# A change to a kernel

A Trainium2 kernel in raw Bass. Each change is traced through the code before it is run; then its result is given, and at the end why.

## The inputs

From the reference program:

~~~python
kernel_name = 'mk_seq_preln_d1_jaxref_r8_f4f777'
_drawn_inputs = setup_inputs
def setup_inputs(seed: int=0):
    np.random.seed(seed)
    _w = jnp.asarray
    def _L0_attn_setup():
        import jax, jax.numpy as jnp
        import numpy as np
        import math
        D = 128
        H = 16
        HEAD_D = D // H
        T = 256
        B = 4
        key = jax.random.key(seed)
        k1, k2, k3 = jax.random.split(key, 3)
        x = jax.random.normal(k1, (B, T, D), dtype=jnp.float32)
        w_attn = jax.random.normal(k2, (D, D + 2 * HEAD_D), dtype=jnp.float32) * (1.0 / math.sqrt(D))
        w_proj = jax.random.normal(k3, (D, D), dtype=jnp.float32) * (1.0 / math.sqrt(D))
        return {'x': x, 'w_attn': w_attn, 'w_proj': w_proj}
    _L0_attn_in = _L0_attn_setup()
    def _L0_ffn_setup():
        import jax, jax.numpy as jnp
        import numpy as np
        DIM = 128
        HEADS = 8
        NUM_EXPERTS = 8192
        NUM_KEYS = 32
        DIM_KEY = 64
        TOPK = 16
        def _rmsnorm(v, g):
            scale = jnp.sqrt(jnp.asarray(v.shape[-1], v.dtype))
            n = jnp.maximum(jnp.linalg.norm(v, axis=-1, keepdims=True), 1e-12)
            return v / n * g * scale
        key = jax.random.key(seed)
        ks = jax.random.split(key, 6)
        B, N = (2, 64)
        x = jax.random.normal(ks[0], (B, N, DIM), dtype=jnp.float32)
        gamma = jnp.ones((DIM,), dtype=jnp.float32)
        wq = jax.random.normal(ks[1], (2 * HEADS * DIM_KEY, DIM), dtype=jnp.float32) * 0.02
        keys = jax.random.normal(ks[2], (HEADS, NUM_KEYS, 2, DIM_KEY), dtype=jnp.float32) * 0.02
        table_down = jax.random.normal(ks[3], (NUM_EXPERTS, DIM), dtype=jnp.float32) * 0.02
        table_up = jax.random.normal(ks[4], (NUM_EXPERTS, DIM), dtype=jnp.float32) * 0.02
        return {'x': x, 'gamma': gamma, 'wq': wq, 'keys': keys, 'table_down': table_down, 'table_up': table_up}
    _L0_ffn_in = _L0_ffn_setup()
    _d = {'L0_attn_x': _L0_attn_in['x'], 'L0_attn_w_attn': _L0_attn_in['w_attn'], 'L0_attn_w_proj': _L0_attn_in['w_proj'], 'L0_ffn_gamma': _L0_ffn_in['gamma'], 'L0_ffn_wq': _L0_ffn_in['wq'], 'L0_ffn_keys': _L0_ffn_in['keys'], 'L0_ffn_table_down': _L0_ffn_in['table_down'], 'L0_ffn_table_up': _L0_ffn_in['table_up']}
    _x0 = _d['L0_attn_x']
    _d['L0_attn_x'] = jax.random.normal(jax.random.fold_in(jax.random.key(seed), 1), (16, 256, 128), dtype=_x0.dtype)
    del _x0
    return _d
def setup_inputs(seed=0):
    import zlib
    import numpy as np
    out = dict(_drawn_inputs(seed))
    spreads = {'L0_ffn_gamma': (1.0, 0.6)}
    factors = {'L0_ffn_wq': 8.0, 'L0_ffn_keys': 8.0, 'L0_ffn_table_down': 8.0, 'L0_ffn_table_up': 8.0}
    for name, (base, spread) in spreads.items():
        noise = np.random.default_rng([zlib.crc32(name.encode()), seed]).standard_normal(out[name].shape)
        drawn = base * np.exp(spread * noise) if base else spread * noise
        out[name] = jnp.asarray(drawn.astype(out[name].dtype))
    for name, factor in factors.items():
        out[name] = (out[name] * factor).astype(out[name].dtype)
    return out
~~~

## The kernel

This version passes the check below. Parts that the changes do not touch are left out, as marked.

~~~python
import concourse.bass as bass
from concourse import mybir
from contextlib import ExitStack
FP32 = mybir.dt.float32
BF16 = mybir.dt.bfloat16
FP16 = mybir.dt.float16
ALU = mybir.AluOpType
ACT = mybir.ActivationFunctionType
AX = mybir.AxisListType
P = 128
BATCHES, T, D = 16, 256, 128
TILES = T // P
H, HD = 16, 8
FH, KEYS, DK = 8, 32, 64
EXPERTS = KEYS * KEYS
CH = EXPERTS // P
TOPK = 16
LISTS = 2 * FH
LN_EPS = 1e-5
MASKED = -float(2 ** 100)
LOWEST = -3.0e38
SIM_PEAK = float(2 ** 15)
Q_PIECE = (0, 0, 0, 1, 1, 2)
K_PIECE = (0, 1, 2, 0, 1, 0)
STACK = len(Q_PIECE) * HD
PAIR_BLOCKS = ((0, 1, 16), (1, 1, 8), (2, 2, 5), (4, 4, 3), (8, 8, 1))
PAIRS = sum(na * nb for _, na, nb in PAIR_BLOCKS)
BANK = 512
MAX_STEPS = 12
BUFS = 3
def later(batch):
    return not isinstance(batch, int) or batch > 0
def held(eng, value):
    return value if isinstance(value, int) else eng.to_reg(value)
def build(nc, x, w_attn, w_proj, gamma, wq, keys, down, up, consts, out):
    ctx = ExitStack()
    with ctx:
        def sb(name, shape, dt=FP32):
            return ctx.enter_context(nc.sbuf_tensor(name, shape, dt))
        raised = {}
        def signal(name, per_batch=1):
            sem = ctx.enter_context(nc.semaphore(name))
            raised[sem] = per_batch
            return sem
        def at(sem, batch, n):
            return batch * raised[sem] + n
        def every(sem, batch):
            return at(sem, batch, raised[sem])
        q_scratch = nc.dram_tensor("q_scratch", (P, 3, T), BF16, kind="Internal").ap()
        SEL = P + 2 * BANK + T
        ident = sb("ident", [P, P])
        cb = sb("cb", [P, SEL], BF16)
        ident_bf = cb[:, 0:P]
        mask_q = cb[:, P:P + BANK].rearrange("p (n k) -> p n k", k=P)
        mask_t = cb[:, P + BANK:P + 2 * BANK].rearrange("p (n k) -> p n k", k=P)
        ones_row = cb[0:1, P + 2 * BANK:SEL]
        ident_h = sb("ident_h", [P, P], FP16)
        sel = sb("sel", [P, EXPERTS], FP16)
        wa = sb("wa", [P, D + 2 * HD])
        wp = sb("wp", [P, D])
        gam = sb("gam", [P, 1])
# ... lines 62 to 73 left out
        qk_rest = sb("qk_rest", [P, 2 * T])
        v_next = sb("v_next", [P, TILES, HD])
        q_stack = sb("q_stack", [STACK + 1, H, T], BF16)
        k_stack = sb("k_stack", [STACK + 1, T], BF16)
        q_ahead = sb("q_ahead", [STACK, H, T], BF16)
        k_ahead = sb("k_ahead", [STACK, T], BF16)
        v_blocks = sb("v_blocks", [P, TILES, 4 * (32 + HD)])
        one_blocks = sb("one_blocks", [P, 4 * (32 + HD)])
        late_scores = sb("late_scores", [P, H, T], BF16)
        halves = [sb("halves", [P, H, TILES, P], BF16)]
# ... lines 84 to 107 left out
        pieces_t = sb("pieces_t", [P, TILES, FH, P], FP16)
        top = sb("top", [P, TILES, LISTS, TOPK])
        left = sb("left", [P, LISTS, KEYS])
        cand = sb("cand", [P, FH, PAIRS])
        cand_left = sb("cand_left", [P, FH, PAIRS])
        best = sb("best", [P, TILES, FH, TOPK])
        size = sb("size", [P, TILES, FH])
        cut = sb("cut", [P, TILES, FH])
        shifted = sb("shifted", [P, TILES, FH, TOPK])
        exps = sb("exps", [P, TILES, FH, TOPK])
        total = sb("total", [P, TILES, FH])
        log_total = sb("log_total", [P, TILES, FH])
        neg_lse = sb("neg_lse", [P, TILES, FH])
        prob = sb("prob", [P, TILES * FH, EXPERTS])
        acc = sb("acc", [P, TILES, EXPERTS])
        act_t = sb("act_t", [P, CH, T])
        gated_t = sb("gated_t", [P, CH, T])
        fin = sb("fin", [P, TILES, D])
        consts_f, wqs, keyt, wkey_sq, all_ones = [
            prob[:, :, :].rearrange("p a b -> p (a b)")[0:rows, end - width:end] for rows, width, end in (
                (P, SEL + EXPERTS, SEL + EXPERTS), (DK, LISTS * D, 6 * EXPERTS), (DK, LISTS * KEYS, 13 * BANK),
                (P, LISTS * KEYS, 14 * BANK), (P, P, 15 * BANK))]
        score = [ctx.enter_context(nc.psum_tensor(f"score{n}", [P, EXPERTS], FP32)) for n in range(BUFS)]
        att = [score[2][:, n * BANK:(n + 1) * BANK] for n in range(2)]
        misc = [ctx.enter_context(nc.psum_tensor(f"misc{n}", [P, BANK], FP32)) for n in range(2)]
        weights_in = signal("weights_in")
        wa_in = signal("wa_in")
        ident_in = signal("ident_in")
        consts_in = signal("consts_in")
        ones_in = signal("ones_in")
        setup_pool = signal("setup_pool", 5)
        setup_dve = signal("setup_dve")
        wkey_made = signal("wkey_made")
        wkey_read = signal("wkey_read")
        setup_done = signal("setup_done", 2)
        x_in = signal("x_in", 16)
        ln1_step = signal("ln1_step", 5)
        rstd1_made = signal("rstd1_made")
        x_centred = signal("x_centred")
        xhat_made = signal("xhat_made")
        xhat_tp = signal("xhat_tp")
        xhat_t_made = signal("xhat_t_made")
        qk_made = signal("qk_made")
        v_made = signal("v_made")
        qk_high = signal("qk_high")
        qk_rest_made = signal("qk_rest_made")
        qk_middle = signal("qk_middle")
# ... lines 155 to 158 left out
        ahead_in = signal("ahead_in", 16 * 2 * len(Q_PIECE))
        max_scores = signal("max_scores", MAX_STEPS)
        max_kept = signal("max_kept", MAX_STEPS)
        max_step = signal("max_step", 6)
        max_tp = signal("max_tp")
        max_t_made = signal("max_t_made")
        max_row_in = signal("max_row_in", 16)
        att_scores = signal("att_scores", MAX_STEPS)
        att_probs = signal("att_probs", MAX_STEPS)
        v_copied = signal("v_copied")
        av_made = signal("av_made")
# ... lines 170 to 189 left out
        KEY_STEPS = 3 * LISTS
        PAIR_STEPS = len(PAIR_BLOCKS) + 1 + 3 * FH + 1
# ... lines 192 to 199 left out
        prob_made = signal("prob_made", TILES * FH)
        prob_masked = signal("prob_masked", TILES * FH)
        acc_added = signal("acc_added", TILES * (FH - 1))
        late_added = signal("late_added", FH - 1)
# ... lines 204 to 211 left out
        def schedule(eng, prologue, iteration):
            prologue()
            iteration(0, d=False, f=True, a=True, m=True, p=True)
            with eng.Fori(1, BATCHES - 3) as i:
                iteration(i, d=True, f=True, a=True, m=True, p=True)
            iteration(BATCHES - 3, d=True, f=True, a=True, m=True, p=False)
            iteration(BATCHES - 2, d=True, f=True, a=True, m=False, p=False)
            iteration(BATCHES - 1, d=True, f=True, a=False, m=False, p=False)
            iteration(BATCHES, d=True, f=False, a=False, m=False, p=False)
        @block.sync
        def _(eng):
            x_v = x.rearrange("b (j p) d -> b p j d", p=P)
            out_v = out.rearrange("b (j p) d -> b p j d", p=P)
            def load_x(b):
                value = held(eng, at(xhat_made, b, 0))
                if later(b):
                    eng.wait_ge(setup_dve, 1)
                    eng.wait_ge(xhat_made, value)
                eng.dma_start(xin[:, :, :], x_v[b]).then_inc(x_in, 16)
            def load_residual(b):
                value = held(eng, at(x2_made, b, 0))
                if later(b):
                    eng.wait_ge(setup_dve, 1)
                    eng.wait_ge(x2_made, value)
                eng.dma_start(xres[:, :, :], x_v[b]).then_inc(xres_in, 16)
            def store_pieces(b):
                value = held(eng, every(qk_high, b))
                read = held(eng, at(stack_in, b, 0))
                eng.wait_ge(qk_high, value)
                eng.wait_ge(qk_middle, value)
                eng.wait_ge(qk_low, value)
                if later(b):
                    eng.wait_ge(stack_in, read)
                    eng.wait_ge(ahead_in, read)
                eng.dma_start(q_scratch, qk_piece[:, :, 0:T]).then_inc(scratch_in, 16)
            def look_ahead(b):
                used = held(eng, at(max_scores, b, 0))
                stored = held(eng, every(scratch_in, b))
                if later(b):
                    eng.wait_ge(max_scores, used)
                for c in range(len(K_PIECE)):
                    eng.dma_start(k_ahead[c * HD:(c + 1) * HD, :],
                                  qk_piece[D - 2 * HD:D - HD, K_PIECE[c], T:2 * T]).then_inc(ahead_in, 16)
                eng.wait_ge(scratch_in, stored)
                view = q_scratch.rearrange("(h d) s t -> s d h t", d=HD)
                for c in range(len(Q_PIECE)):
                    eng.dma_start(q_ahead[c * HD:(c + 1) * HD, :, :], view[Q_PIECE[c]]).then_inc(ahead_in, 16)
            def stack_pieces(b):
                used = held(eng, at(att_scores, b, 0))
                stored = held(eng, every(scratch_in, b))
                if later(b):
                    eng.wait_ge(att_scores, used)
                for c in range(len(K_PIECE)):
                    eng.dma_start(k_stack[c * HD:(c + 1) * HD, :],
                                  qk_piece[D - 2 * HD:D - HD, K_PIECE[c], T:2 * T]).then_inc(stack_in, 16)
                eng.wait_ge(scratch_in, stored)
                view = q_scratch.rearrange("(h d) s t -> s d h t", d=HD)
                for c in range(len(Q_PIECE)):
                    eng.dma_start(q_stack[c * HD:(c + 1) * HD, :, :], view[Q_PIECE[c]]).then_inc(stack_in, 16)
            def place_max_row(b):
                value = held(eng, every(max_t_made, b))
                used = held(eng, at(att_scores, b, 0))
                eng.wait_ge(max_t_made, value)
                if later(b):
                    eng.wait_ge(att_scores, used)
                row = q_stack[STACK:STACK + 1, :, :].rearrange("o h (j t) -> o (h j) t", t=P)
                eng.dma_start(row, max_t[:, :]).then_inc(max_row_in, 16)
            def store(b):
                value = held(eng, every(fin_made, b))
                eng.wait_ge(setup_dve, 1)
                eng.wait_ge(fin_made, value)
                eng.dma_start(out_v[b], fin[:, :, :]).then_inc(out_stored, 16)
            def prologue():
# ... lines 285 to 288 left out
                load_x(1)
                for dst, src in ((wp[:, :], w_proj), (gam[:, :], gamma), (wqs[:, :], wq.rearrange("k l d -> k (l d)")),
                                 (keyt[:, :], keys), (wdt[:, :], down),
                                 (wu[:, :, :], up.rearrange("(c p) d -> p c d", p=P))):
                    eng.dma_start(dst, src).then_inc(weights_in, 16)
                eng.wait_ge(setup_dve, 3)
                eng.dma_start(k_stack[STACK:STACK + 1, :], ones_row).then_inc(ones_in, 16)
# ... lines 296 to 323 left out
        def _(eng):
# ... lines 325 to 337 left out
            def qk_low_piece(b):
                eng.wait_ge(qk_middle, every(qk_middle, b))
                if later(b):
                    eng.wait_ge(stack_in, at(stack_in, b, 0))
                    eng.wait_ge(ahead_in, at(ahead_in, b, 0))
                    eng.wait_ge(scratch_in, at(scratch_in, b, 0))
                eng.tensor_tensor(qk_piece[:, 2, :], qk_rest[:, :], qk_piece[:, 1, :],
                                  ALU.subtract).then_inc(qk_low, 1)
# ... lines 346 to 358 left out
            def sim_low_piece(b, j):
                eng.wait_ge(sim_high, at(sim_high, b, j + 1))
                if later(b):
                    eng.wait_ge(piece_tp, at(piece_tp, b, 0))
                v = sim[:, j, :].rearrange("p (h k) -> p h k", h=FH)
                eng.tensor_tensor(pieces[:, j, :, 1, :], v, pieces[:, j, :, 0, :],
                                  ALU.subtract).then_inc(sim_low, 1)
            def add_head(b, j, h):
                eng.wait_ge(prob_masked, at(prob_masked, b, j * FH + h + 1))
                if h == 1:
                    if later(b):
                        eng.wait_ge(acc_tp, at(acc_tp, b, 0))
                    so_far = prob[:, j * FH, :]
                else:
                    eng.wait_ge(acc_added, at(acc_added, b, j * (FH - 1) + h - 1))
                    so_far = acc[:, j, :]
                eng.tensor_tensor(acc[:, j, :], so_far, prob[:, j * FH + h, :], ALU.add).then_inc(acc_added, 1)
            def prologue():
# ... lines 377 to 380 left out
                eng.wait_ge(setup_pool, 4)
                eng.memset(one_blocks[:, :].rearrange("p (m w) -> p m w", m=4)[:, :, 0:HD],
                           1.0).then_inc(setup_pool, 1)
                make_xhat(0)
# ... lines 385 to 416 left out
        def _(eng):
            def xhat_back(b):
                eng.wait_ge(xhat_tp, every(xhat_tp, b))
                if later(b):
                    eng.wait_ge(v_made, at(v_made, b, 0))
                eng.activation(xhat_t[:, :], misc[0][:, 0:T], ACT.Copy).then_inc(xhat_t_made, 1)
            def qk_high_piece(b):
                eng.wait_ge(qk_made, every(qk_made, b))
                if later(b):
                    eng.wait_ge(stack_in, at(stack_in, b, 0))
                    eng.wait_ge(ahead_in, at(ahead_in, b, 0))
                    eng.wait_ge(scratch_in, at(scratch_in, b, 0))
                eng.activation(qk_piece[:, 0, :], misc[1][:, :], ACT.Copy).then_inc(qk_high, 1)
            def qk_middle_piece(b):
                eng.wait_ge(qk_rest_made, every(qk_rest_made, b))
                eng.activation(qk_piece[:, 1, :], qk_rest[:, :], ACT.Copy).then_inc(qk_middle, 1)
            def v_back(b):
                eng.wait_ge(v_made, every(v_made, b))
                if later(b):
                    eng.wait_ge(v_copied, at(v_copied, b, 0))
                eng.activation(v_next[:, :, :], misc[0][:, 0:TILES * HD].rearrange("p (j e) -> p j e", e=HD),
                               ACT.Copy).then_inc(v_next_made, 1)
            def copy_v(b):
                if later(b):
                    eng.wait_ge(av_made, at(av_made, b, 0))
                else:
                    eng.wait_ge(setup_pool, 5)
                eng.wait_ge(v_next_made, every(v_next_made, b))
                eng.activation(v_blocks[:, :, :].rearrange("p j (m w) -> p j m w", m=4)[:, :, :, 0:HD],
                               v_next[:, :, :].unsqueeze(2).broadcast_to([P, TILES, 4, HD]),
                               ACT.Copy).then_inc(v_copied, 1)
            def max_scores_back(b, u):
                eng.wait_ge(max_scores, at(max_scores, b, u + 1))
                if u == 0 and later(b):
                    eng.wait_ge(max_step, at(max_step, b, 0))
                if u < 4:
                    dst = halves[0][:, 4 * u:4 * u + 4, 0, :]
                    src = att[u % 2][:, :].rearrange("p (h k) -> p h k", h=4)
                else:
                    dst = late_scores[:, 2 * (u - 4):2 * (u - 3), :].rearrange("p h k -> p (h k)")
                    src = att[u % 2][:, :]
                eng.activation(dst, src, ACT.Copy).then_inc(max_kept, 1)
            def max_back(b):
                eng.wait_ge(max_tp, every(max_tp, b))
                if later(b):
                    eng.wait_ge(max_row_in, at(max_row_in, b, 0))
                eng.activation(max_t[:, :], misc[0][0:H * TILES, 0:P], ACT.Copy).then_inc(max_t_made, 1)
            def att_exp(b, u):
                if u == 0 and later(b):
                    eng.wait_ge(av_made, at(av_made, b, 0))
                eng.wait_ge(att_scores, at(att_scores, b, u + 1))
                if u < 8:
                    dst = probs0[:, 2 * u:2 * u + 2, :].rearrange("p h t -> p (h t)")
                else:
                    dst = probs1[:, 4 * (u - 8):4 * (u - 7), :].rearrange("p h t -> p (h t)")
                eng.activation(dst, att[u % 2][:, :], ACT.Exp, scale=float(HD) ** -0.5).then_inc(att_probs, 1)
            def age_x2(b):
                eng.wait_ge(x2_copied, every(x2_copied, b))
                if later(b):
                    eng.wait_ge(fin_made, at(fin_made, b, 0))
                eng.activation(x2_aged[:, :, :], x2_kept[:, :, :], ACT.Copy).then_inc(x2_moved, 1)
            def copy_x2(b):
                eng.wait_ge(x2_made, every(x2_made, b))
                if later(b):
                    eng.wait_ge(x2_moved, at(x2_moved, b, 0))
                eng.activation(x2_kept[:, :, :], x2[:, :, :], ACT.Copy).then_inc(x2_copied, 1)
            def xn_back(b):
                eng.wait_ge(xn_tp, every(xn_tp, b))
                if later(b):
                    eng.wait_ge(hidden, at(hidden, b, 0))
                    eng.wait_ge(sim_made, at(sim_made, b, 0))
                eng.activation(xn_t[:, :], misc[0][:, 0:T], ACT.Copy).then_inc(xn_t_made, 1)
            def sim_back(b, j):
                eng.wait_ge(sim_made, at(sim_made, b, j + 1))
                if later(b):
                    eng.wait_ge(key_step, at(key_step, b, 0))
                    eng.wait_ge(sim_low, at(sim_low, b, 0))
                eng.activation(sim[:, j, :], misc[1 - j][:, :], ACT.Copy).then_inc(sim_kept, 1)
            def sim_high_piece(b, j):
                eng.wait_ge(sim_kept, at(sim_kept, b, j + 1))
                if later(b):
                    eng.wait_ge(piece_tp, at(piece_tp, b, 0))
                v = sim[:, j, :].rearrange("p (h k) -> p h k", h=FH)
                eng.activation(pieces[:, j, :, 0, :], v, ACT.Copy).then_inc(sim_high, 1)
            def pieces_back(b, j):
                eng.wait_ge(piece_tp, at(piece_tp, b, j + 1))
                if later(b):
                    eng.wait_ge(scores_made, at(scores_made, b, 0))
                eng.activation(pieces_t[:, j, :, :].rearrange("p h t -> p (h t)"),
                               misc[j][:, :].bitcast(FP16), ACT.Copy).then_inc(piece_t_made, 1)
            def activate(b, j):
                if j == 0:
                    eng.preload_act_table_set("gelu_and_others")
                eng.wait_ge(hidden, at(hidden, b, j + 1))
                if later(b):
                    eng.wait_ge(gated, at(gated, b - 1, j + 1))
                eng.activation(act_t[:, :, j * P:(j + 1) * P], score[j][:, :].rearrange("p (c t) -> p c t", t=P),
                               ACT.Gelu).then_inc(act_made, 1)
                if j == 1:
                    eng.preload_act_table_set("natural_log_exp_and_others")
            def best_exp(b, j):
                eng.wait_ge(shifted_made, at(shifted_made, b, j + 1))
                if not later(b):
                    eng.wait_ge(unit_step, 6)
                eng.activation(exps[:, j, :, :].rearrange("p h k -> p (h k)"),
                               shifted[:, j, :, :].rearrange("p h k -> p (h k)"), ACT.Exp,
                               scale=unit[:, :]).then_inc(exps_made, 1)
            def log_sum(b, j):
                eng.wait_ge(total_made, at(total_made, b, j + 1))
                eng.activation(log_total[:, j, :], total[:, j, :], ACT.Ln).then_inc(log_made, 1)
            def pair_probs(b, j, h):
                g = j * FH + h
                if h == 0:
                    eng.wait_ge(lse_step, at(lse_step, b, j + 1))
                eng.wait_ge(scores_made, at(scores_made, b, g + 1))
                if later(b):
                    eng.wait_ge(acc_added, at(acc_added, b - 1, j * (FH - 1) + max(h, 1)))
                elif g == 0:
                    eng.wait_ge(setup_dve, 3)
                    eng.wait_ge(norms_made, 1)
                eng.activation(prob[:, g, :], score[g % BUFS][:, :], ACT.Exp, bias=neg_lse[:, j, h:h + 1],
                               scale=unit[:, :]).then_inc(prob_made, 1)
            def prologue():
                eng.preload_act_table_set("natural_log_exp_and_others")
# ... lines 541 to 545 left out
                xhat_back(1)
                for u in range(MAX_STEPS):
                    max_scores_back(0, u)
                qk_high_piece(1)
                v_back(1)
                qk_middle_piece(1)
                max_back(0)
                for u in range(MAX_STEPS):
                    att_exp(0, u)
                xhat_back(2)
                for u in range(MAX_STEPS):
                    max_scores_back(1, u)
                xn_back(0)
# ... lines 559 to 567 left out
            def iteration(i, d, f, a, m, p):
# ... lines 569 to 573 left out
                if a:
                    for u in range(10, MAX_STEPS):
                        att_exp(i + 1, u)
                if f:
# ... lines 578 to 585 left out
                if m:
                    for u in range(6, MAX_STEPS):
                        max_scores_back(i + 2, u)
                    copy_v(i + 2)
# ... lines 590 to 632 left out
        def _(eng):
# ... lines 634 to 647 left out
            def qk_remainder(b):
                eng.wait_ge(qk_high, every(qk_high, b))
                eng.wait_ge(qk_made, every(qk_made, b))
                if later(b):
                    eng.wait_ge(qk_low, at(qk_low, b, 0))
                eng.tensor_tensor(qk_rest[:, :], misc[1][:, :], qk_piece[:, 0, :],
                                  ALU.subtract).then_inc(qk_rest_made, 1)
            def fold_max(b, first, last):
                if first == 0:
                    eng.wait_ge(max_kept, every(max_kept, b))
                    eng.tensor_tensor(halves[0][:, :, 1, :], late_scores[:, :, 0:P], late_scores[:, :, P:T],
                                      ALU.max).then_inc(max_step, 1)
# ... lines 660 to 672 left out
            def make_y(b):
                if later(b):
                    eng.wait_ge(proj_made, at(proj_made, b, 0))
                eng.wait_ge(av_made, every(av_made, b))
                eng.reciprocal(y_t[:, :], misc[0][:, T:2 * T]).then_inc(y_inverse, 1)
                eng.wait_ge(y_inverse, every(y_inverse, b))
                eng.tensor_tensor(y_t[:, :], misc[0][:, 0:T], y_t[:, :], ALU.mult).then_inc(y_t_made, 1)
# ... lines 680 to 725 left out
            def select_pairs(b, j):
# ... lines 727 to 729 left out
                for a0, na, nb in PAIR_BLOCKS:
                    dst = cand[:, :, col:col + na * nb].rearrange("p h (a b) -> p h a b", b=nb)
                    xs = top[:, j, 0:LISTS:2, a0:a0 + na].unsqueeze(3).broadcast_to([P, FH, na, nb])
                    ys = top[:, j, 1:LISTS:2, 0:nb].unsqueeze(2).broadcast_to([P, FH, na, nb])
                    eng.tensor_tensor(dst, xs, ys, ALU.add).then_inc(pair_step, 1)
                    col += na * nb
                ends = top[:, j, :, 0:TOPK:TOPK - 1].rearrange("p (h a) e -> p h a e", a=2)
# ... lines 737 to 761 left out
                eng.tensor_tensor(shifted[:, j, :, :], best[:, j, :, :],
                                  best[:, j, :, 0:1].broadcast_to([P, FH, TOPK]),
                                  ALU.subtract).then_inc(shifted_made, 1)
                eng.scalar_tensor_tensor(cut[:, j, :], size[:, j, :], -float(2 ** -21), best[:, j, :, TOPK - 1],
                                         ALU.mult, ALU.add).then_inc(pair_step, 1)
            def sum_best(b, j):
                eng.wait_ge(exps_made, at(exps_made, b, j + 1))
                eng.tensor_reduce(total[:, j, :], exps[:, j, :, :], AX.X, ALU.add).then_inc(total_made, 1)
            def log_sum_exp(b, j):
                if later(b):
                    eng.wait_ge(prob_made, at(prob_made, b, 0))
                eng.wait_ge(log_made, at(log_made, b, j + 1))
                eng.scalar_tensor_tensor(neg_lse[:, j, :], best[:, j, :, 0], neg_unit[:, :],
                                         log_total[:, j, :], ALU.mult, ALU.subtract).then_inc(lse_step, 1)
            def mask(b, j, h):
                g = j * FH + h
                if h == 0:
                    eng.wait_ge(pair_step, at(pair_step, b, (j + 1) * PAIR_STEPS))
                eng.wait_ge(prob_made, at(prob_made, b, g + 1))
                eng.scalar_tensor_tensor(prob[:, g, :], score[g % BUFS][:, :], cut[:, j, h:h + 1], prob[:, g, :],
                                         ALU.is_ge, ALU.mult).then_inc(prob_masked, 1)
            def add_late_head(h):
                g = FH + h
                eng.wait_ge(prob_masked, at(prob_masked, BATCHES - 1, g + 1))
                if h == 1:
                    eng.wait_ge(acc_tp, at(acc_tp, BATCHES - 1, 0))
                else:
                    eng.wait_ge(late_added, h - 1)
                so_far = prob[:, FH, :] if h == 1 else acc[:, 1, :]
                eng.tensor_tensor(acc[:, 1, :], so_far, prob[:, g, :], ALU.add).then_inc(late_added, 1)
            def gate(b, j):
                eng.wait_ge(act_made, every(act_made, b))
                if later(b):
                    eng.wait_ge(down_made, at(down_made, b, 0))
                eng.wait_ge(acc_tp, at(acc_tp, b, j + 1))
                toks = slice(j * P, (j + 1) * P)
                eng.tensor_tensor(gated_t[:, :, toks], score[j][:, :].rearrange("p (c t) -> p c t", t=P),
                                  act_t[:, :, toks], ALU.mult).then_inc(gated, 1)
            def finish(b):
                eng.wait_ge(down_made, every(down_made, b))
                if isinstance(b, int) and b == BATCHES - 1:
                    residual = x2_kept
                    eng.wait_ge(x2_copied, every(x2_copied, b))
                else:
                    residual = x2_aged
                    eng.wait_ge(x2_moved, every(x2_moved, b))
# ... lines 808 to 812 left out
            def prologue():
# ... lines 814 to 823 left out
                eng.wait_ge(wkey_made, 1)
                eng.tensor_scalar(wkey[:, :], score[0][:, BANK:2 * BANK], gam[:, 0:1], None,
                                  ALU.mult).then_inc(wkey_read, 1)
                eng.wait_ge(wkey_read, 1)
# ... lines 828 to 830 left out
                eng.wait_ge(norms_made, 1)
                eng.tensor_reduce(unit[:, :], score[0][:, 0:BANK], AX.X, ALU.max).then_inc(unit_step, 1)
                eng.wait_ge(unit_step, 2)
                eng.tensor_scalar(unit[:, :], unit[:, :], 1e-30, D / SIM_PEAK ** 2, ALU.max,
# ... lines 835 to 844 left out
            def iteration(i, d, f, a, m, p):
# ... lines 846 to 876 left out
                if f:
# ... lines 878 to 880 left out
                    if not a:
                        mask(i, 1, 1)
                        add_late_head(1)
                    for h in range(1 if a else 2, FH):
                        mask(i, 1, h)
                        if not a:
                            add_late_head(h)
                        if d and h == 4:
                            finish(i - 1)
                elif d:
                    finish(i - 1)
            schedule(eng, prologue, iteration)
        @block.tensor
        def _(eng):
            def fold_keys():
                eng.wait_ge(weights_in, 6 * 16)
                for l in range(LISTS):
                    ins = eng.matmul(score[0][:, BANK + l * KEYS:BANK + (l + 1) * KEYS], wqs[:, l * D:(l + 1) * D],
                                     keyt[:, l * KEYS:(l + 1) * KEYS], start=True, stop=True)
                ins.then_inc(wkey_made, 1)
            def two_transposes(bank, src, sig):
                for j in range(TILES):
                    ins = eng.transpose(bank[:, j * P:(j + 1) * P], src[:, j, :], ident[:, :])
                ins.then_inc(sig, 1)
            def xhat_transpose(b, reader, of_batch):
                eng.wait_ge(xhat_made, every(xhat_made, b))
                eng.wait_ge(reader, every(reader, of_batch))
                two_transposes(misc[0], xhat, xhat_tp)
            def project_qkv(b, reader, of_batch):
                eng.wait_ge(xhat_t_made, every(xhat_t_made, b))
                eng.wait_ge(reader, every(reader, of_batch))
                eng.matmul(misc[1][:, 0:T], wa[:, 0:D], xhat_t[:, :], start=True, stop=True)
                eng.matmul(misc[1][:, T:2 * T], wa[:, 2 * HD:D + 2 * HD], xhat_t[:, :],
                           start=True, stop=True).then_inc(qk_made, 1)
                for j in range(TILES):
                    ins = eng.matmul(misc[0][:, j * HD:(j + 1) * HD], xhat_t[:, j * P:(j + 1) * P],
                                     wa[:, D + HD:D + 2 * HD], start=True, stop=True)
                ins.then_inc(v_made, 1)
            def scores_for_max(b, u):
                if u == 0:
                    if later(b):
                        eng.wait_ge(att_probs, at(att_probs, b, 0))
                    eng.wait_ge(ahead_in, every(ahead_in, b))
                elif u > 1:
                    eng.wait_ge(max_kept, at(max_kept, b, u - 1))
                bank = att[u % 2]
                nh, nk, h0, j = (4, P, 4 * u, 0) if u < 4 else (2, T, 2 * (u - 4), 1)
                for n in range(nh):
                    eng.matmul(bank[:, n * nk:(n + 1) * nk], q_ahead[:, h0 + n, j * P:(j + 1) * P],
                               k_ahead[:, 0:nk], start=n == 0, stop=False)
                late = bank[:, :].rearrange("p (n k) -> p n k", k=nk)[:, :, nk - P:nk]
                ins = eng.matmul(late, ident_bf, mask_q[:, 0:nh, :], start=False, stop=True)
                ins.then_inc(max_scores, 1)
            def max_transpose(b, reader, of_batch):
                eng.wait_ge(max_step, every(max_step, b))
                eng.wait_ge(reader, every(reader, of_batch))
                eng.transpose(misc[0][0:H * TILES, 0:P], neg_max[:, :, :].rearrange("p h j -> p (h j)"),
                              ident[:, :]).then_inc(max_tp, 1)
            def scores_for_probs(b, u):
                if u == 0:
                    eng.wait_ge(stack_in, every(stack_in, b))
                    eng.wait_ge(max_row_in, every(max_row_in, b))
                    if not later(b):
                        eng.wait_ge(ones_in, 16)
                    if isinstance(b, int) and b < 2:
                        eng.wait_ge(max_kept, every(max_kept, b))
                    else:
                        eng.wait_ge(prob_masked, at(prob_masked, b - 2, TILES * FH - 1))
                elif u > 1:
                    eng.wait_ge(att_probs, at(att_probs, b, u - 1))
                bank = att[u % 2]
                if u < 8:
                    nq, k, q = T, k_stack[:, 0:P], q_stack[:, 2 * u:2 * u + 2, :]
                else:
                    nq, k, q = P, k_stack[:, P:T], q_stack[:, 4 * (u - 8):4 * (u - 7), P:T]
                eng.matmul(bank[:, :], k, q, start=True, stop=False)
                early = bank[:, :].rearrange("p (n t) -> p n t", t=nq)[:, :, 0:P]
                eng.matmul(early, ident_bf, mask_t[:, 0:BANK // nq, :], start=False, stop=True).then_inc(att_scores, 1)
            def weigh_values(b, j, reader, of_batch):
                if j == 0:
                    eng.wait_ge(v_copied, every(v_copied, b))
                    eng.wait_ge(reader, every(reader, of_batch))
                    eng.wait_ge(att_probs, at(att_probs, b, 8))
                else:
                    eng.wait_ge(att_probs, every(att_probs, b))
                for m in range(4):
                    for n in range(2):
                        for g in range(4):
                            block = (one_blocks[:, :] if n else v_blocks[:, j, :])[:, 32 * m:32 * m + 32]
                            rows = misc[0][32 * g:32 * g + 32, n * T:(n + 1) * T]
                            if j == 0:
                                eng.matmul(rows, block, probs0[:, 4 * g + m, :], start=m + n == 0, stop=False)
                            else:
                                ins = eng.matmul(rows[:, P:T], block, probs1[:, 4 * g + m, :], start=False,
                                                 stop=m + n == 4)
                if j == 1:
                    ins.then_inc(av_made, 1)
            def project_y(b, reader, of_batch):
                eng.wait_ge(y_t_made, every(y_t_made, b))
                eng.wait_ge(reader, every(reader, of_batch))
                for j in range(TILES):
                    ins = eng.matmul(misc[1][:, j * D:(j + 1) * D], y_t[:, j * P:(j + 1) * P], wp[:, :],
                                     start=True, stop=True)
                ins.then_inc(proj_made, 1)
            def xn_transpose(b, reader, of_batch):
                eng.wait_ge(xn_made, every(xn_made, b))
                eng.wait_ge(reader, every(reader, of_batch))
                two_transposes(misc[0], xn, xn_tp)
            def key_scores(b, j, reader, of_batch):
                eng.wait_ge(reader, every(reader, of_batch))
                eng.wait_ge(xn_t_made, every(xn_t_made, b))
                eng.matmul(misc[1 - j][:, :], xn_t[:, j * P:(j + 1) * P], wkey[:, :],
                           start=True, stop=True).then_inc(sim_made, 1)
            def hidden_units(b, j):
                if later(b):
                    eng.wait_ge(gated, at(gated, b - 1, j + 1))
                for c in range(CH):
                    ins = eng.matmul(score[j][:, c * P:(c + 1) * P], wdt[:, c * P:(c + 1) * P],
                                     xn_t[:, j * P:(j + 1) * P], start=True, stop=True)
                ins.then_inc(hidden, 1)
            def piece_transposes(b, j, reader, of_batch):
                eng.wait_ge(sim_kept, every(sim_kept, b))
                eng.wait_ge(reader, every(reader, of_batch))
                eng.wait_ge(sim_low, at(sim_low, b, j + 1))
                dst = misc[j][:, :].bitcast(FP16)
                for h in range(FH):
                    ins = eng.transpose(dst[:, h * P:(h + 1) * P],
                                        pieces[:, j, h, :, :].rearrange("p s k -> p (s k)"), ident_h[:, :])
                ins.then_inc(piece_tp, 1)
            def pair_scores(b, j, h, a, m):
                g = j * FH + h
                if h == 0:
                    eng.wait_ge(piece_t_made, at(piece_t_made, b, j + 1))
                if g < 2:
                    eng.wait_ge(act_made, at(act_made, b, g + 1))
                elif g == 2 and m:
                    eng.wait_ge(max_kept, every(max_kept, b + 2))
                elif g == 2 and a:
                    eng.wait_ge(att_probs, every(att_probs, b + 1))
                elif g == 2:
                    eng.wait_ge(prob_masked, at(prob_masked, b - 1, TILES * FH - 1))
                else:
                    eng.wait_ge(prob_masked, at(prob_masked, b, g - 2))
                for half in range(2):
                    cols = slice(half * BANK, (half + 1) * BANK)
                    ins = eng.matmul(score[g % BUFS][:, cols], pieces_t[:, j, h, :], sel[:, cols],
                                     start=True, stop=True)
                ins.then_inc(scores_made, 1)
            def acc_transposes(b, j):
                eng.wait_ge(prob_masked, every(prob_masked, b))
                if j == 1 and isinstance(b, int) and b == BATCHES - 1:
                    eng.wait_ge(late_added, FH - 1)
                else:
                    eng.wait_ge(acc_added, at(acc_added, b, (FH - 1) * (j + 1)))
                for c in range(CH):
                    ins = eng.transpose(score[j][:, c * P:(c + 1) * P], acc[:, j, c * P:(c + 1) * P], ident[:, :])
                ins.then_inc(acc_tp, 1)
            def expert_output(b, j, chunks, reader, of_batch):
                if j == 0 and chunks[0] == 0:
                    eng.wait_ge(reader, every(reader, of_batch))
                eng.wait_ge(gated, at(gated, b, j + 1))
                for c in chunks:
                    ins = eng.matmul(misc[1][:, j * D:(j + 1) * D], gated_t[:, c, j * P:(j + 1) * P],
                                     wu[:, c, :], start=c == 0, stop=c == CH - 1)
                if chunks[-1] == CH - 1:
                    ins.then_inc(down_made, 1)
            def keep_busy(bank, count):
                for _ in range(count):
                    eng.matmul(bank[:, 0:T], ident_h[:, :], sel[:, 0:T], start=True, stop=True)
            def prologue():
                eng.wait_ge(ident_in, 16)
                xhat_transpose(0, setup_pool, 0)
# ... lines 1053 to 1055 left out
                eng.wait_ge(setup_dve, 3)
                keep_busy(score[1], 40)
                for u in range(MAX_STEPS):
                    scores_for_max(0, u)
                project_qkv(1, qk_rest_made, 0)
                fold_keys()
                max_transpose(0, v_next_made, 1)
                keep_busy(score[1], 16)
                eng.wait_ge(unit_step, 1)
                eng.matmul(score[0][:, 0:BANK], all_ones[:, :], wkey_sq[:, :], start=True,
                           stop=True).then_inc(norms_made, 1)
                for u in range(MAX_STEPS):
                    scores_for_probs(0, u)
                xhat_transpose(2, max_t_made, 0)
                weigh_values(0, 0, xhat_t_made, 2)
                weigh_values(0, 1, xhat_t_made, 2)
                for u in range(4):
                    scores_for_max(1, u)
                project_y(0, qk_rest_made, 1)
                eng.wait_ge(setup_done, 2)
                for u in range(4, MAX_STEPS):
                    scores_for_max(1, u)
                xn_transpose(0, y_t_made, 0)
                key_scores(0, 0, x2_made, 0)
                key_scores(0, 1, xn_t_made, 0)
                eng.wait_ge(sim_kept, every(sim_kept, 0))
                project_qkv(2, v_copied, 1)
                max_transpose(1, v_next_made, 2)
            def iteration(i, d, f, a, m, p):
                if a:
                    eng.wait_ge(max_t_made, every(max_t_made, i + 1))
                    for u in range(6):
                        scores_for_probs(i + 1, u)
                        keep_busy(misc[0], 2)
                if d:
                    acc_transposes(i - 1, 0)
                if a:
                    for u in range(6, 8):
                        scores_for_probs(i + 1, u)
                if f:
                    if isinstance(i, int) and i == BATCHES - 1:
                        piece_transposes(i, 0, sim_kept, i)
                    else:
                        piece_transposes(i, 0, max_t_made, i + 1)
                if a:
                    for u in range(8, 10):
                        scores_for_probs(i + 1, u)
                if f:
                    if isinstance(i, int) and i < 2:
                        piece_transposes(i, 1, qk_rest_made, i + 2)
                    else:
                        piece_transposes(i, 1, fin_made, i - 2)
                if a:
                    for u in range(10, MAX_STEPS):
                        scores_for_probs(i + 1, u)
                if m:
                    for u in range(6):
                        scores_for_max(i + 2, u)
                if a:
                    weigh_values(i + 1, 0, piece_t_made, i)
                    weigh_values(i + 1, 1, piece_t_made, i)
                if m:
                    for u in range(6, MAX_STEPS):
                        scores_for_max(i + 2, u)
                if d:
                    acc_transposes(i - 1, 1)
                if f:
                    hidden_units(i, 0)
                if a:
                    project_y(i + 1, piece_t_made, i)
                if f:
                    hidden_units(i, 1)
                if a:
                    xn_transpose(i + 1, y_t_made, i + 1)
                if f:
                    pair_scores(i, 0, 0, a, m)
                if a:
                    key_scores(i + 1, 0, x2_made, i + 1)
                    key_scores(i + 1, 1, xn_t_made, i + 1)
                if f:
                    pair_scores(i, 0, 1, a, m)
                    pair_scores(i, 0, 2, a, m)
                if p:
                    xhat_transpose(i + 3, sim_kept, i + 1)
                if f:
                    pair_scores(i, 0, 3, a, m)
                    pair_scores(i, 0, 4, a, m)
                if p:
                    project_qkv(i + 3, sim_kept, i + 1)
# ... lines 1145 to 1147 left out
                if m:
                    if p:
                        max_transpose(i + 2, v_next_made, i + 3)
                    else:
                        max_transpose(i + 2, sim_kept, i + 1)
                if d:
                    if p:
                        reader, of_batch = qk_rest_made, i + 3
                    elif a:
                        reader, of_batch = sim_kept, i + 1
                    elif f:
                        reader, of_batch = piece_t_made, i
                    else:
                        reader, of_batch = fin_made, i - 2
                for n in range(4):
                    if f:
                        pair_scores(i, 1, n, a, m)
                    if d:
                        expert_output(i - 1, n // 2, range(4 * (n % 2), 4 * (n % 2) + 4), reader, of_batch)
                if m:
                    eng.wait_ge(max_t_made, every(max_t_made, i + 2))
# ... lines 1169 to 1174 left out
def constants():
    import numpy as np
    eye = np.eye(P, dtype=np.float32)
    q, k = np.arange(P)[:, None], np.arange(P)[None, :]
    tri = np.where(k > q, np.float32(MASKED), np.float32(0))
    masks = [np.tile(tri, (1, 4)), np.tile(tri.T, (1, 4))]
    pair = np.arange(EXPERTS)
    spread = np.concatenate([(np.arange(KEYS)[:, None] == pair // KEYS),
                             (np.arange(KEYS)[:, None] == pair % KEYS)]).astype(np.float32)
    return np.hstack([eye] + masks + [np.ones((P, T), np.float32), np.vstack([spread, spread])])
def kernel(L0_attn_x, L0_attn_w_attn, L0_attn_w_proj, L0_ffn_gamma, L0_ffn_wq, L0_ffn_keys,
# ... lines 1186 to 1202 left out
    args = [nc.dram_tensor(n, a.shape, mybir.dt.from_np(a.dtype), kind="ExternalInput").ap()
            for n, a in arrays.items()]
    out = nc.dram_tensor("out", (BATCHES, T, D), FP32, kind="ExternalOutput").ap()
# ... lines 1206 to 1209 left out
~~~

## The check

Each version is built for the chip and then run in the instruction-level simulator with its race detector on. The run must end, and the outputs must be finite and agree with the reference within bounds. A version can fail by a data race, a semaphore race, a deadlock, NaN or inf, wrong values, a read of memory that it has not written, or a refusal by the build. The simulator fills memory that was never written with NaN and refuses most reads of bytes that still belong to an earlier tile.

## Change 1, to the kernel above

~~~diff
--- before.py
+++ after.py
@@ -27,6 +27,7 @@
 PAIRS = sum(na * nb for _, na, nb in PAIR_BLOCKS)
 BANK = 512
 MAX_STEPS = 12
+ATT_BANKS = 4
 BUFS = 3
 def later(batch):
     return not isinstance(batch, int) or batch > 0
@@ -128,7 +129,7 @@
                 (P, SEL + EXPERTS, SEL + EXPERTS), (DK, LISTS * D, 6 * EXPERTS), (DK, LISTS * KEYS, 13 * BANK),
                 (P, LISTS * KEYS, 14 * BANK), (P, P, 15 * BANK))]
         score = [ctx.enter_context(nc.psum_tensor(f"score{n}", [P, EXPERTS], FP32)) for n in range(BUFS)]
-        att = [score[2][:, n * BANK:(n + 1) * BANK] for n in range(2)]
+        att = [score[2 - n // 2][:, (n % 2) * BANK:(n % 2 + 1) * BANK] for n in range(ATT_BANKS)]
         misc = [ctx.enter_context(nc.psum_tensor(f"misc{n}", [P, BANK], FP32)) for n in range(2)]
         weights_in = signal("weights_in")
         wa_in = signal("wa_in")
@@ -451,10 +452,10 @@
                     eng.wait_ge(max_step, at(max_step, b, 0))
                 if u < 4:
                     dst = halves[0][:, 4 * u:4 * u + 4, 0, :]
-                    src = att[u % 2][:, :].rearrange("p (h k) -> p h k", h=4)
+                    src = att[u % ATT_BANKS][:, :].rearrange("p (h k) -> p h k", h=4)
                 else:
                     dst = late_scores[:, 2 * (u - 4):2 * (u - 3), :].rearrange("p h k -> p (h k)")
-                    src = att[u % 2][:, :]
+                    src = att[u % ATT_BANKS][:, :]
                 eng.activation(dst, src, ACT.Copy).then_inc(max_kept, 1)
             def max_back(b):
                 eng.wait_ge(max_tp, every(max_tp, b))
@@ -469,7 +470,7 @@
                     dst = probs0[:, 2 * u:2 * u + 2, :].rearrange("p h t -> p (h t)")
                 else:
                     dst = probs1[:, 4 * (u - 8):4 * (u - 7), :].rearrange("p h t -> p (h t)")
-                eng.activation(dst, att[u % 2][:, :], ACT.Exp, scale=float(HD) ** -0.5).then_inc(att_probs, 1)
+                eng.activation(dst, att[u % ATT_BANKS][:, :], ACT.Exp, scale=float(HD) ** -0.5).then_inc(att_probs, 1)
             def age_x2(b):
                 eng.wait_ge(x2_copied, every(x2_copied, b))
                 if later(b):
@@ -918,12 +919,12 @@
                 ins.then_inc(v_made, 1)
             def scores_for_max(b, u):
                 if u == 0:
-                    if later(b):
-                        eng.wait_ge(att_probs, at(att_probs, b, 0))
                     eng.wait_ge(ahead_in, every(ahead_in, b))
-                elif u > 1:
-                    eng.wait_ge(max_kept, at(max_kept, b, u - 1))
-                bank = att[u % 2]
+                if u >= ATT_BANKS:
+                    eng.wait_ge(max_kept, at(max_kept, b, u - ATT_BANKS + 1))
+                elif later(b):
+                    eng.wait_ge(att_probs, at(att_probs, b - 1, MAX_STEPS - ATT_BANKS + u + 1))
+                bank = att[u % ATT_BANKS]
                 nh, nk, h0, j = (4, P, 4 * u, 0) if u < 4 else (2, T, 2 * (u - 4), 1)
                 for n in range(nh):
                     eng.matmul(bank[:, n * nk:(n + 1) * nk], q_ahead[:, h0 + n, j * P:(j + 1) * P],
@@ -946,9 +947,9 @@
                         eng.wait_ge(max_kept, every(max_kept, b))
                     else:
                         eng.wait_ge(prob_masked, at(prob_masked, b - 2, TILES * FH - 1))
-                elif u > 1:
-                    eng.wait_ge(att_probs, at(att_probs, b, u - 1))
-                bank = att[u % 2]
+                elif u >= ATT_BANKS:
+                    eng.wait_ge(att_probs, at(att_probs, b, u - ATT_BANKS + 1))
+                bank = att[u % ATT_BANKS]
                 if u < 8:
                     nq, k, q = T, k_stack[:, 0:P], q_stack[:, 2 * u:2 * u + 2, :]
                 else:
@@ -994,6 +995,8 @@
             def hidden_units(b, j):
                 if later(b):
                     eng.wait_ge(gated, at(gated, b - 1, j + 1))
+                else:
+                    eng.wait_ge(max_kept, every(max_kept, b + 2))
                 for c in range(CH):
                     ins = eng.matmul(score[j][:, c * P:(c + 1) * P], wdt[:, c * P:(c + 1) * P],
                                      xn_t[:, j * P:(j + 1) * P], start=True, stop=True)
@@ -1026,7 +1029,9 @@
                     ins = eng.matmul(score[g % BUFS][:, cols], pieces_t[:, j, h, :], sel[:, cols],
                                      start=True, stop=True)
                 ins.then_inc(scores_made, 1)
-            def acc_transposes(b, j):
+            def acc_transposes(b, j, reader, of_batch):
+                if j == 1:
+                    eng.wait_ge(reader, every(reader, of_batch))
                 eng.wait_ge(prob_masked, every(prob_masked, b))
                 if j == 1 and isinstance(b, int) and b == BATCHES - 1:
                     eng.wait_ge(late_added, FH - 1)
@@ -1088,7 +1093,7 @@
                         scores_for_probs(i + 1, u)
                         keep_busy(misc[0], 2)
                 if d:
-                    acc_transposes(i - 1, 0)
+                    acc_transposes(i - 1, 0, prob_masked, i - 1)
                 if a:
                     for u in range(6, 8):
                         scores_for_probs(i + 1, u)
@@ -1118,7 +1123,12 @@
                     for u in range(6, MAX_STEPS):
                         scores_for_max(i + 2, u)
                 if d:
-                    acc_transposes(i - 1, 1)
+                    if m:
+                        acc_transposes(i - 1, 1, max_kept, i + 2)
+                    elif a:
+                        acc_transposes(i - 1, 1, att_probs, i + 1)
+                    else:
+                        acc_transposes(i - 1, 1, prob_masked, i - 1)
                 if f:
                     hidden_units(i, 0)
                 if a:
~~~

### Trace

**Step 1. Hunks in diff order.**
- A constant `ATT_BANKS = 4` is added.
- `att` becomes four views: att[0] and att[1] are the low and high banks of score[2]; att[2] and att[3] are those of score[1].
- `max_scores_back` and `att_exp` (ScalarE) index `u % ATT_BANKS`.
- `scores_for_max` loses its u == 0 wait on all of att_probs of b-1. It waits on `max_kept` four steps back, or for u < 4 on late att_probs counts of b-1.
- `scores_for_probs` waits on att_probs four steps back.
- `hidden_units` for batch 0 gains a wait on `max_kept` of batch 2.
- `acc_transposes` gains a reader, used only for j == 1.
- The callers pass `prob_masked`, `max_kept` or `att_probs`.

**Step 2. Bank geometry.** score is three tensors of 1024 fp32, two banks each, and misc is two of one bank, so all 8 banks are in use before and after. For n = 2, `score[2 - n // 2]` is score[1], columns 0:512; n = 3 gives columns 512:1024. Each view is one whole 2 KiB bank, and each matmul output stays inside one. score[0] is never an att view, so `fold_keys` and the norms matmul into score[0] do not meet the new banks.

**Step 3. Prologue, batch 0, maxima.** `keep_busy(score[1], 40)` writes att[2] columns 0:256, then `scores_for_max(0, u)` follows on the same engine. For u = 2 the first matmul has `start=n == 0`. The Trainium skill's PSUM page says such a flag clears the written bits of the whole bank over the quadrants written, so the busy matmuls leave no residue: n = 1 to 3 find clear bits and overwrite, and the mask matmul adds. That page also says matmuls land in issue order, which orders the two writers. u = 4 waits max_kept 1 and rewrites bank 0, read by copy 0. u = 11 waits max_kept 8, copy 7, bank 3. Right.

**Step 4. Does `keep_busy(score[1], 16)` overwrite att[2] while copy 10 reads it?** It comes after `max_transpose(0, v_next_made, 1)`, which waits `every(max_step, 0)` = 6. The opening `fold_max` step holds `eng.wait_ge(max_kept, every(max_kept, b))` = 12 before its increment. All twelve copies are therefore read before the busy matmuls. The question closes on that chain, although part of `fold_max` is not printed.

**Step 5. Prologue, probabilities of batch 0.** u = 0 waits `every(max_kept, 0)`; u = 2 and 3 write score[1] after the busy matmuls, with start=True. u = 4 waits att_probs 1 (bank 0), u = 11 waits 8 (bank 3). Then `scores_for_max(1, 0..3)` waits att_probs `at(0, 8 + u + 1)` = 9, 10, 11, 12. The last users of banks 0 to 3 are exps 8, 9, 10, 11, whose increments are exactly 9 to 12. The replacement for the removed wait matches, bank by bank.

**Step 6. Did the removed u == 0 wait order anything besides the banks?** It held the matmul until all of `att_exp(b - 1)` had ended. The matmul reads q_ahead and k_ahead, guarded by `ahead_in`, which stays. Copies into halves and late_scores run on ScalarE after their own `max_scores` counts, and their u == 0 wait on max_step is untouched. By u = 3 the count 12 is reached anyway. The definitions of probs0 and probs1 are left out, but `weigh_values` reads them after `scores_for_max` 0..5 in both versions, and it has its own att_probs waits, so those readers did not need the removed wait.

**Step 7. Iteration 0.** `scores_for_probs(1, 0)` waits max_kept 24, which frees all four banks of `scores_for_max(1)`. `scores_for_max(2, 0)` waits att_probs 12 + 9 = 21. No acc_transposes runs, so the next writer of score[1] is `hidden_units(0, 1)`. Does it race with copies 10 and 11 of batch 2? The new else branch waits `every(max_kept, 2)` = 36 first; it does so at j = 0 also. That gives the order.

**Step 8. Can that new wait hang?** All twelve `scores_for_max(2, u)` precede it in the TensorE stream. ScalarE's loop `for u in range(6, MAX_STEPS)` is contiguous, each copy waiting only on max_scores. Even the last matmul group needs max_kept up to copy 7 alone, and copies 8 to 11 need nothing later from TensorE. The old code needed copy 9 at the same place, so ScalarE demonstrably gets into that loop without hidden_units, and nothing inside it waits on hidden. No cycle.

**Step 9. Middle trip, i = 5: first write to score[1].** `scores_for_probs(6, 0)` waits `prob_masked` at(4, 15). Pair scores of batch 4 use score[g % 3]: score[1] for g = 1, 4, 7, 10, 13; score[2] for 2, 5, 8, 11, 14; g = 15 is in score[0]. Count 15 covers masks 0 to 14, and `mask` reads after `prob_made` of the same g, so both readers of g = 13 are finished. Is the transposed acc of batch 4 still waiting to be read in score[1]? No: `acc_transposes(4, 1)` comes later in this trip. The read by `gate(3, 1)` preceded `hidden_units(4, 1)`, which waited `gated`.

**Step 10. Same trip, leaving score[1].** `scores_for_max(7, 2)` waits att_probs for exp 10 of batch 6. Then `acc_transposes(4, 1, max_kept, 7)` waits all twelve copies and writes score[1]; gate(4, 1) waits acc_tp; `hidden_units(5, 1)` waits gated(4, 2); `activate(5, 1)` reads; `pair_scores(5, 0, 1)` waits act_made 2. g = 2 on score[2] still waits `every(max_kept, 7)`. The chain has no gap. `acc_transposes(4, 0)` writes only score[0] after prob_masked, as previously, so ignoring its reader is harmless. The added max_kept wait at j = 1 is served by the same ScalarE loop as in step 8.

**Step 11. Last trips.** i = 14: m is false and a true; the reader is att_probs of 15, already awaited by `weigh_values(15, 1)`. g = 2 waits the same count. i = 15: a is false; no att use, and prob_masked of 14 frees score[1]. i = 16: acc_transposes(15, 1) waits prob_masked of 15 and late_added. For i = 13, `p` false leaves m true, hence max_kept of 15. All indices stay within 0..15.

**Step 12. Semaphores and engines.** max_kept and att_probs are raised by ScalarE alone and prob_masked by VectorE alone, and those engines are strict FIFO by the Trainium skill's PSUM page, so intermediate counts name definite instructions. While TensorE writes one att bank, ScalarE reads another: different banks, so no collision under that page's bank rule. In the new waits `b - 1` is used only under `later(b)`, and loop-valued b follows the same arithmetic as existing waits.

**Step 13. Unprinted places.** Lines 1053 to 1055, 1145 to 1147, 1169 to 1174 and parts of the VectorE prologue could touch score[1]; nothing printed suggests a conflicting use.

**Step 14. Weighing.** No fault follows from the printed lines. The riskiest new access is score[1] being handed from the attention scores to the transposes and hidden units; it is closed by `acc_transposes(i - 1, 1, max_kept, i + 2)` and, for batch 0, by `eng.wait_ge(max_kept, every(max_kept, b + 2))`. The forecast is that the version passes, with the remaining doubt in the unprinted lines.

Verdict before the run: it passes the check (chance of passing: 90 in 100).

### Result

The version passed the check. It also gave the right result on a Trainium2 chip.

## Why change 1 passed

A near version failed with a data race:

~~~text
PsumBankConflict: PSUM bank conflict (core 0): PE WRITE(score1) and the earlier Activation READ(score1) both use PSUM bank 2, partitions 0-31, and nothing orders them: the earlier instruction is Activation instruction #83 and engine PE is only synchronized with Activation instructions through #80.
Prior Instruction I-926 : ACT Activation wait:S[max_scores]>=35 out=[dt.bfloat16@late_scores_set+3072:[[4096, 128], [1, 512]]] in=[dt.float32@score1_set:[[1024, 128], [1, 512]], 0, 1, 0] func=ActivationFunctionType.Copy  update:S[max_kept]++1
[cut]
~~~

From that version to this one:

~~~diff
--- before.py
+++ after.py
@@ -996,4 +996,6 @@
                 if later(b):
                     eng.wait_ge(gated, at(gated, b - 1, j + 1))
+                else:
+                    eng.wait_ge(max_kept, every(max_kept, b + 2))
                 for c in range(CH):
                     ins = eng.matmul(score[j][:, c * P:(c + 1) * P], wdt[:, c * P:(c + 1) * P],
~~~

The change puts att[2] and att[3] into score[1], which hidden_units, acc_transposes and pair_scores also write. The most fragile place is iteration 0. There acc_transposes does not run (`d=False`), so hidden_units(0, 1) is the first printed writer of score[1] after scores_for_max(2, ·). For batch 0 no `gated` wait applies.

The rule, from the code and the message: a wait covers only the copies up to its count. scores_for_max(2, 11) waits `max_kept` 24 + 8 = 32, which covers copies 0 to 7. Copies 10 (att[2]) and 11 (att[3]) remain open. The added `eng.wait_ge(max_kept, every(max_kept, b + 2))` is 36 for b = 0 and closes both.

The near version lacks that line. Its message names Activation #83, a copy waiting `max_scores` >= 35 = 24 + 11, so batch 2, u = 10, from score1. PE was synchronized only through #80, three copies earlier: copy 7. The message does not print the PE instruction; hidden_units(0, 1) is the likely one, since the only edit is its wait. In later trips acc_transposes(i - 1, 1, max_kept, i + 2) does this job.

In the kernel before the change att lay wholly in score[2], so hidden_units, writing score[0] and score[1], never met it.

The trace in hindsight. Step 7 decided it: it asked whether hidden_units(0, 1) races with copies 10 and 11 of batch 2 and closed it with count 36, the pair side the near version's message shows.

Step 6 is false in "`weigh_values` reads them after `scores_for_max` 0..5 in both versions": the prologue issues weigh_values(0, ·) before scores_for_max(1, ·). The claim holds in iteration only; the conclusion, that those readers did not need the removed wait, stands on the own att_probs waits of `weigh_values`.

Steps 4 and 13 leaned on left-out lines; the passing check settles that doubt for the simulator, and the chip gave the right result. Step 8's no-hang argument is confirmed by the completed run.

To carry over. When a rotating buffer grows into a bank with other writers, check the first trip separately: guards skipped for batch 0, or calls skipped in that trip, may have been the only order between the last readers of the new slots and the next writer.
